# # Rescheduling the attention pair loop: softmax sums and inverse rows move to earlier steps, and the group-norm statistics products move from the maxes PSUM tensor to side

A Trainium2 kernel in raw Bass, reviewed for correctness before it was run.

## The reference

~~~python
import numpy as np
import jax
import jax.numpy as jnp
def _softmax(x, axis=-1):
    return jax.nn.softmax(x, axis=axis)
def _gelu(x):
    return jax.nn.gelu(x, approximate=True)
def _silu(x):
    return jax.nn.silu(x)
def _sigmoid(x):
    return jax.nn.sigmoid(x)
def _layernorm(x, axis=-1, eps=1e-5):
    m = jnp.mean(x, axis=axis, keepdims=True)
    v = jnp.var(x, axis=axis, keepdims=True)
    return (x - m) / jnp.sqrt(v + eps)
def _scatter_add(tgt, idx, src, axis=0):
    return tgt.at[idx].add(src)
def _segment_sum(src, seg, n):
    return jax.ops.segment_sum(src, seg, n)
kernel_name = 'mk_conv_seq_d1_conv_nchw512_1da565'
def setup_inputs(seed: int = 0):
    np.random.seed(seed)
    _w = jnp.asarray
    def _rec_inputs():
        import jax
        import jax.numpy as jnp
        _gk = jax.random.key(seed)
        x = 7.22e-05 + 1 * jax.random.normal(jax.random.fold_in(_gk, 1), (16, 512, 32, 32), jnp.float32)
        return x
    x = _rec_inputs()
    def _L0_conv_setup():
        import jax, jax.numpy as jnp
        import numpy as np
        NUM_HEADS = 8
        NUM_GROUPS = 32
        EPS = 1e-05
        def group_norm(x, w, b):
            B, C, H, W = x.shape
            xg = x.reshape(B, NUM_GROUPS, -1)
            mean = xg.mean(axis=-1, keepdims=True)
            var = xg.var(axis=-1, keepdims=True)
            xg = (xg - mean) * jax.lax.rsqrt(var + EPS)
            return xg.reshape(B, C, H, W) * w[None, :, None, None] + b[None, :, None, None]
        key = jax.random.key(seed)
        ks = jax.random.split(key, 3)
        B, C, H, W = (16, 512, 32, 32)
        x = jax.random.normal(ks[0], (B, C, H, W), dtype=jnp.float32)
        norm_w = jnp.ones((C,), jnp.float32)
        norm_b = jnp.zeros((C,), jnp.float32)
        qkv_w = jax.random.normal(ks[1], (3 * C, C), dtype=jnp.float32) * C ** (-0.5)
        qkv_b = jnp.zeros((3 * C,), jnp.float32)
        proj_w = jax.random.normal(ks[2], (C, C), dtype=jnp.float32) * C ** (-0.5)
        proj_b = jnp.zeros((C,), jnp.float32)
        return {'x': x, 'norm_w': norm_w, 'norm_b': norm_b, 'qkv_w': qkv_w, 'qkv_b': qkv_b, 'proj_w': proj_w, 'proj_b': proj_b}
    _L0_conv_all = _L0_conv_setup()
    _L0_conv_in = {k: v for k, v in _L0_conv_all.items() if k in ('norm_w', 'norm_b', 'qkv_w', 'qkv_b', 'proj_w', 'proj_b', )}
    del _L0_conv_all
    return {
        "x": x,
        "L0_conv_norm_w": _L0_conv_in["norm_w"],
        "L0_conv_norm_b": _L0_conv_in["norm_b"],
        "L0_conv_qkv_w": _L0_conv_in["qkv_w"],
        "L0_conv_qkv_b": _L0_conv_in["qkv_b"],
        "L0_conv_proj_w": _L0_conv_in["proj_w"],
        "L0_conv_proj_b": _L0_conv_in["proj_b"],
    }
def reference(x, L0_conv_norm_w, L0_conv_norm_b, L0_conv_qkv_w, L0_conv_qkv_b, L0_conv_proj_w, L0_conv_proj_b):
    import jax
    import jax.numpy as jnp
    def _L0_conv_ref(x, norm_w, norm_b, qkv_w, qkv_b, proj_w, proj_b):
        import jax, jax.numpy as jnp
        import numpy as np
        NUM_HEADS = 8
        NUM_GROUPS = 32
        EPS = 1e-05
        def group_norm(x, w, b):
            B, C, H, W = x.shape
            xg = x.reshape(B, NUM_GROUPS, -1)
            mean = xg.mean(axis=-1, keepdims=True)
            var = xg.var(axis=-1, keepdims=True)
            xg = (xg - mean) * jax.lax.rsqrt(var + EPS)
            return xg.reshape(B, C, H, W) * w[None, :, None, None] + b[None, :, None, None]
        B, C, H, W = x.shape
        nh, hd = (NUM_HEADS, C // NUM_HEADS)
        L = H * W
        h = group_norm(x, norm_w, norm_b)
        qkv = jnp.einsum('oc,bcl->bol', qkv_w, h.reshape(B, C, L)) + qkv_b[None, :, None]
        qkv = qkv.reshape(B, 3, nh, hd, L)
        qkv = jnp.transpose(qkv, (1, 0, 2, 4, 3))
        q, k, v = (qkv[0], qkv[1], qkv[2])
        scale = hd ** (-0.5)
        attn = jax.nn.softmax(jnp.einsum('bnqd,bnkd->bnqk', q, k) * scale, axis=-1)
        h = jnp.einsum('bnqk,bnkd->bnqd', attn, v)
        h = jnp.transpose(h, (0, 1, 3, 2)).reshape(B, C, L)
        h = jnp.einsum('oc,bcl->bol', proj_w, h) + proj_b[None, :, None]
        return h.reshape(B, C, H, W) + x
    def _gn(v, G=32, eps=1e-5):
        B_, C_, H_, W_ = v.shape
        g = v.reshape(B_, G, C_ // G, H_, W_)
        m = jnp.mean(g, axis=(2, 3, 4), keepdims=True)
        s = jnp.var(g, axis=(2, 3, 4), keepdims=True)
        return ((g - m) / jnp.sqrt(s + eps)).reshape(v.shape)
    def _ln_c(v, eps=1e-6):
        m = jnp.mean(v, axis=1, keepdims=True)
        s = jnp.var(v, axis=1, keepdims=True)
        return (v - m) / jnp.sqrt(s + eps)
    def _ln_t(v, eps=1e-5):
        m = jnp.mean(v, axis=-1, keepdims=True)
        s = jnp.var(v, axis=-1, keepdims=True)
        return (v - m) / jnp.sqrt(s + eps)
    def _to_tokens(v):
        B_, C_, H_, W_ = v.shape
        return v.reshape(B_, C_, H_ * W_).transpose(0, 2, 1)
    def _from_tokens(t, like):
        B_, C_, H_, W_ = like.shape
        return t.transpose(0, 2, 1).reshape(B_, C_, H_, W_)
    x = _L0_conv_ref(x, L0_conv_norm_w, L0_conv_norm_b, L0_conv_qkv_w, L0_conv_qkv_b, L0_conv_proj_w, L0_conv_proj_b)
    return x
_drawn_inputs = setup_inputs
def setup_inputs(seed=0):
    import zlib
    import numpy as np
    out = dict(_drawn_inputs(seed))
    spreads = {'L0_conv_norm_w': (1.0, 0.2),
     'L0_conv_norm_b': (0.0, 0.1),
     'L0_conv_qkv_b': (0.0, 0.1),
     'L0_conv_proj_b': (0.0, 0.1)}
    factors = {}
    for name, (base, spread) in spreads.items():
        noise = np.random.default_rng([zlib.crc32(name.encode()), seed]).standard_normal(out[name].shape)
        drawn = base * np.exp(spread * noise) if base else spread * noise
        out[name] = jnp.asarray(drawn.astype(out[name].dtype))
    for name, factor in factors.items():
        out[name] = (out[name] * factor).astype(out[name].dtype)
    return out
~~~

## The kernel before

This version passed the check below.

Parts that the change does not touch are left out, as marked.

~~~python
from contextlib import ExitStack
import numpy as np
import concourse.bass as bass
from concourse import mybir
ALU = mybir.AluOpType
ACT = mybir.ActivationFunctionType
AX_X = mybir.AxisListType.X
F32 = mybir.dt.float32
F16 = mybir.dt.float16
P = 128
GROUPS = 32
EPS = 1e-5
TINY = 1e-30
P_SHIFT = 6.0 * float(np.log(2.0))
M_SCALE = 64.0
INV_SCALE = 4096.0
def ds(start, size):
    return bass.ds(start, size)
def build_attention_block(nc, x, norm_w, norm_b, qkv_w, qkv_b, proj_w, proj_b, ident_in, group_in, out):
    B, C, H, W = x.shape
    L = H * W
    HEADS = 8
    D = C // HEADS
    CT = C // P
    LT = L // P
    PAIRS = HEADS // 2
    T = B * PAIRS
    HALF = L // 2
    UNITS = LT
    ROWS = 3 * C + C
    RT = ROWS // P
    SCALE = float(D) ** -0.5
    assert D == 64 and HALF == 512 and CT == 4 and LT == 8 and PAIRS == CT
    Q0, Q1, K0, K1, V0, V1, O0, O1 = range(8)
    def side_uses(t):
        return 6 + 6 * t if isinstance(t, int) and t < PAIRS else 8 * t - 2
    EARLY_TILE = {3: 1, 4: 3, 5: 5, 6: 6}
    LATE_TILE = {2: 0, 3: 2, 4: 4, 6: 7}
    x_tiles = x.rearrange("b (t p) h w -> (b t) p (h w)", p=P)
    out_tiles = out.rearrange("b (t p) h w -> (b t) p (h w)", p=P)
    value_rows = nc.dram_tensor("value_rows", [2, C], F32, kind="Internal").ap()
    with ExitStack() as ctx:
        def sb(name, shape, dt=F32):
            return ctx.enter_context(nc.sbuf_tensor(name, shape, dt))
        def sem(name):
            return ctx.enter_context(nc.semaphore(name))
        def sems(name):
            return [sem(f"{name}{i}") for i in range(2)]
        w_hi = sb("w_hi", [P, CT, ROWS], F16)
        w_lo = sb("w_lo", [P, CT, ROWS], F16)
        h_hi = sb("h_hi", [P, 2 * CT, L], F16)
        h_lo = sb("h_lo", [P, 2 * CT, L], F16)
        o_hi = sb("o_hi", [P, 2 * PAIRS, L], F16)
        o_lo = sb("o_lo", [P, 2 * PAIRS, L], F16)
        x_norm = sb("x_norm", [P, L])
        x_res = [sb(f"x_res{i}", [P, HALF]) for i in range(2)]
        y_tile = [sb(f"y_tile{i}", [P, HALF]) for i in range(2)]
        qk_full = [sb(f"qk_full{i}", [P, HALF]) for i in range(2)]
        qk = sb("qk", [P, 2, 2, L], F16)
# ... lines 60 to 76 left out
        ident16 = sb("ident16", [P, P], F16)
        group_mean = sb("group_mean", [P, P])
        ones = sb("ones", [P, 2])
        neg_max = [sb(f"neg_max{i}", [P, LT]) for i in range(2)]
# ... lines 81 to 95 left out
        stats = sb("stats", [P, 2, 6])
        mean_var = sb("mean_var", [P, 2])
        g_mean = sb("g_mean", [P, 1])
        dev = sb("dev", [P, 1])
        dev2 = sb("dev2", [P, 1])
        spread = sb("spread", [P, 1])
        var_eps = sb("var_eps", [P, 1])
        rstd = sb("rstd", [P, 1])
        minus_half = sb("minus_half", [P, 1])
# ... lines 105 to 109 left out
        NORM_W, NORM_B, V_BIAS, V_SCALE = range(4)
        score = [ctx.enter_context(nc.psum_tensor(f"score{i}", [P, 2, HALF], F32)) for i in range(2)]
        maxes = ctx.enter_context(nc.psum_tensor("maxes", [P, L], F32))
        pv = ctx.enter_context(nc.psum_tensor("pv", [P, HALF], F32))
        side = ctx.enter_context(nc.psum_tensor("side", [P, HALF], F32))
# ... lines 115 to 194 left out
        LAST_USES = side_uses(T - 1) + 2
        @block.sync
        def _(sp):
# ... lines 198 to 205 left out
            sp.dma_start(ident[:], ident_in).then_inc(s_setup_in, 16)
            sp.dma_start(group_mean[:], group_in).then_inc(s_setup_in, 16)
            qkv_rows = qkv_w.rearrange("(t p) c -> p t c", p=P)
            sp.dma_start(row_homes[0].rearrange("p (t c) -> p t c", c=C), qkv_rows[:, 0:8, :]).then_inc(s_w_in, 16)
# ... lines 210 to 253 left out
            load_values(0)
            def pair(t, before, after, qkv, norm, proj):
                g = 2 * t
                if before:
                    wait_passed(s_exp, UNITS * g)
                load_scores(1)
                if before:
                    wait_passed(s_pfree, 4 + UNITS * g)
                load_values(1)
                if norm:
                    wait_passed(s_hlo, t + CT + 1)
                    load_x(t + CT + 1)
# ... lines 266 to 269 left out
                if after:
                    wait_passed(s_qklo, 2 + 4 * (t + 2))
                    wait_passed(s_exp, UNITS * (g + 1))
                    load_scores(0)
                wait_passed(s_olo, t + 1)
                wait_passed(s_ohi, t + 1)
                shift(g, 0)
                if after:
                    wait_passed(s_vlo, 2 * (t + 2))
                    wait_passed(s_pfree, 4 + UNITS * (g + 1))
                    load_values(0)
                if proj:
                    store(t)
            def flush():
                shift(HEADS * B - 1, 1)
                with sp.Fori(T, T + PAIRS) as t:
                    load_residual(t)
                    store(t)
            steps(sp, pair, flush)
            for i in range(2):
                sp.wait_ge(s_out[i], 16 + 16 * T)
        @block.tensor
        def _(pe):
            pe.wait_ge(s_setup_in, 16 * 6)
            for t in range(RT):
                pe.wait_ge(s_wrow, t + 1)
                if t >= 2:
                    pe.wait_ge(s_wlo, t - 1)
                for c in range(CT):
                    mm = pe.transpose(score[t % 2][:, 0, c * P : (c + 1) * P], w_row(t)[:, c * P : (c + 1) * P], ident[:])
                mm.then_inc(s_wt, 1)
            pe.wait_ge(s_wlo, RT)
            pe.wait_ge(s_consts, 1)
            def group_product(m):
                pe.wait_ge(s_stats, m + 1)
                pe.matmul(maxes[:, 0:1], group_mean[:], mean_var[:, 0:1], start=True, stop=True).then_inc(s_gmean, 1)
            def group_spread(m):
                pe.wait_ge(s_spread, m + 1)
                pe.matmul(maxes[:, 1:2], group_mean[:], spread[:], start=True, stop=True).then_inc(s_gvar, 1)
            for m in range(CT + 1):
                group_product(m)
                group_spread(m)
            def half_of_products(w0, rhs_hi, rhs_lo, slot, qh, part):
                cols = slice(qh * HALF, (qh + 1) * HALF)
                for c in range(2 * part, 2 * part + 2):
                    r_hi, r_lo = (r[:, ds(slot + c, 1), cols].rearrange("p a l -> p (a l)") for r in (rhs_hi, rhs_lo))
                    pe.matmul(side[:], w_hi[:, c, ds(w0, P)], r_hi, start=(c == 0), stop=False)
                    pe.matmul(side[:], w_hi[:, c, ds(w0, P)], r_lo, start=False, stop=False)
                    mm = pe.matmul(side[:], w_lo[:, c, ds(w0, P)], r_hi, start=False, stop=(c == CT - 1))
                return mm
            def value_products(pair_of, slot, vh, part):
                for lt in range(4 * vh + 2 * part, 4 * vh + 2 * part + 2):
                    dst = side[:, (lt % 4) * P : (lt % 4 + 1) * P]
                    for c in range(CT):
                        hh, hl = (h[:, ds(slot + c, 1), lt * P : (lt + 1) * P].rearrange("p a l -> p (a l)") for h in (h_hi, h_lo))
                        wh, wl = (w[:, c, ds(2 * C + P * pair_of, P)] for w in (w_hi, w_lo))
                        pe.matmul(dst, hh, wh, start=(c == 0), stop=False)
                        pe.matmul(dst, hh, wl, start=False, stop=False)
                        mm = pe.matmul(dst, hl, wh, start=False, stop=(c == CT - 1))
                return mm
            def side_product(uses, target, group, part):
                if part == 0:
                    pe.wait_ge(s_side_free, uses + group + 1)
                slot = CT * ((target // CT) % 2) if isinstance(target, int) else CT * ((target >> 2) & 1)
                of = target % CT if isinstance(target, int) else target & 3
                if group in (V0, V1):
                    mm = value_products(of, slot, group - V0, part)
                elif group in (O0, O1):
                    mm = half_of_products(3 * C + P * of, o_hi, o_lo, slot, group - O0, part)
                else:
                    mm = half_of_products((C if group >= K0 else 0) + P * of, h_hi, h_lo, slot, group % 2, part)
                if part == 1:
                    mm.then_inc(s_side_full, 1)
            def max_tile(g, par, t):
                if t == 0:
                    pe.wait_ge(s_load_a[par], 64 * (g // 2 + 1) if isinstance(g, int) else 64 * (g >> 1) + 64)
                else:
                    pe.wait_ge(s_maxed, LT * g + t)
                for half in range(2):
                    mm = pe.matmul(maxes[:, half * HALF : (half + 1) * HALF], q_a[par][:, t * P : (t + 1) * P],
                                   k_a[par][:, half * HALF : (half + 1) * HALF], start=True, stop=True)
                mm.then_inc(s_max, 1)
            def max_rows(g, par):
                pe.wait_ge(s_mcols, g + 1)
                for t in range(LT):
                    mm = pe.matmul(maxes[0:2, t * P : (t + 1) * P], neg_max_parts[par][:, t, :], ident16[:], start=True, stop=True)
                mm.then_inc(s_mrow, 1)
            def scores(t, par, j):
                g = 2 * t + par
                qh, kp = divmod(j, 4)
                if j == 0:
                    pe.wait_ge(s_load_b[par], 32 * (t + 1))
                    pe.wait_ge(s_mrows, g + 1)
                pe.wait_ge(s_free[j % 2], UNITS // 2 * g + j // 2 + 1)
                cols = slice(qh * HALF, (qh + 1) * HALF)
                for i in range(2):
                    keys = slice((2 * kp + i) * P, (2 * kp + i + 1) * P)
                    pe.matmul(score[j % 2][:, i, :], k_a[par][:, keys], q_a[par][:, cols], start=True, stop=False)
                    mm = pe.matmul(score[j % 2][:, i, :], k_b[par][0 : D + 2, keys], q_b[par][0 : D + 2, cols], start=False, stop=True)
                mm.then_inc(s_full[j % 2], 1)
            def values(g, par, j):
                kp = j % 4
                if j == 0:
                    pe.wait_ge(s_load_v[par], 16 * (g // 2 + 1) if isinstance(g, int) else 16 * (g >> 1) + 16)
                if kp == 0 and not (isinstance(g, int) and g == 0 and j == 0):
                    pe.wait_ge(s_oraw, 2 * g + j // 4)
                pe.wait_ge(s_plo, 4 + UNITS * g + j + 1)
                for i in range(2):
                    v = v_head[par][:, 2 * kp + i, :]
# ... lines 379 to 381 left out
            def softmax_sums(g, par):
                pe.wait_ge(s_acc, 2 * (g + 1))
                for t in range(LT):
                    mm = pe.matmul(maxes[:, 8 + t : 9 + t], key_sums[2 * par + t // 4][:, (t % 4) * P : (t % 4 + 1) * P], ones[:, 0:1],
                                   start=True, stop=True)
                mm.then_inc(s_z, 1)
            def inverse_rows(g):
                pe.wait_ge(s_invparts, g + 1)
                for t in range(LT):
                    for part in range(2):
                        mm = pe.matmul(maxes[:, t * P : (t + 1) * P], inv_parts[:, part, t : t + 1].to_broadcast([P, P]), ident16[:],
                                       start=(part == 0), stop=(part == 1))
                mm.then_inc(s_invrow, 1)
            pe.wait_ge(s_hlo, CT)
            for group in range(6):
                for part in range(2):
                    side_product(0, 0, group, part)
            pe.wait_ge(s_hlo, CT + 1)
            for t in range(LT):
                max_tile(0, 0, t)
            max_rows(0, 0)
            def pair(t, before, after, qkv, norm, proj):
                for par in range(2):
                    g = 2 * t + par
                    previous = before or par == 1
                    following = after or par == 0
                    for j in range(UNITS):
                        scores(t, par, j)
                        if j == 0 and par == 1 and norm:
                            group_product(t + CT + 1)
                        if j == 1 and par == 1 and norm:
                            group_spread(t + CT + 1)
                        if j >= 2:
                            values(g, par, j - 2)
                        elif previous:
                            values(g - 1, 1 - par, UNITS - 2 + j)
                        if j == 2 and previous:
                            inverse_rows(g - 1)
                        if following and j in EARLY_TILE:
                            max_tile(g + 1, 1 - par, EARLY_TILE[j])
                        if j == UNITS - 1 and following:
                            max_rows(g + 1, 1 - par)
                        group = (UNITS * par + j) // 2
                        if group in (Q0, V0) and j == 0 and qkv:
                            pe.wait_ge(s_hlo, CT * ((t + 1) >> 2) + CT)
                            pe.sem_inc(s_passed["pe"], 1)
                        if group < O0 and qkv:
                            side_product(side_uses(t), t + 1, group, j % 2)
                        if group >= O0 and proj:
                            if group == O0 and j % 2 == 0:
                                pe.wait_ge(s_olo, 1 + t)
                                pe.wait_ge(s_ohi, 1 + t)
                            side_projection(t, group, j % 2, qkv)
                        if following and j in LATE_TILE:
                            if LATE_TILE[j] == 0 and previous:
                                pe.wait_ge(s_denom, g)
                            max_tile(g + 1, 1 - par, LATE_TILE[j])
                        if j == 1 and par == 1 and norm:
                            pe.wait_ge(s_vareps, t + CT + 2)
                        if j == 1 and previous:
                            softmax_sums(g - 1, 1 - par)
            def side_projection(t, group, part, after_qkv):
                uses = proj_uses(t, after_qkv) - O0
                side_product(uses, t - PAIRS, group, part)
            def flush():
                g = HEADS * B - 1
                for j in range(2):
                    values(g, 1, UNITS - 2 + j)
                softmax_sums(g, 1)
                inverse_rows(g)
                pe.wait_ge(s_olo, 1 + T)
                pe.wait_ge(s_ohi, 1 + T)
                with pe.Fori(0, CT) as c:
                    for group in (O0, O1):
                        for part in range(2):
                            side_product(LAST_USES + 2 * c - O0, T - PAIRS + c, group, part)
            steps(pe, pair, flush)
        @block.scalar
        def _(act):
            for i in range(2):
                act.sem_inc(s_free[i], 1)
            act.sem_inc(s_side_free, 1)
            for t in range(RT):
                act.wait_ge(s_wt, t + 1)
                act.activation(w_hi[:, :, t * P : (t + 1) * P], score[t % 2][:, 0, :].rearrange("p (c r) -> p c r", c=CT),
                               ACT.Copy).then_inc(s_whi, 1)
            def slot_of(m):
                return ds(m % (2 * CT) if isinstance(m, int) else m & (2 * CT - 1), 1)
            def normed_high(m):
                act.wait_ge(s_xnorm, m + 1)
# ... lines 472 to 475 left out
            def side_out(uses, target, group):
                act.wait_ge(s_side_full, uses + group + 1)
                if group in (V0, V1):
                    vh = group - V0
                    if not (isinstance(target, int) and target == 0):
                        act.wait_ge(s_load_v[1], 16 * target)
                    act.activation(v_new[:, :, 4 * vh : 4 * vh + 4, 0:D], side[:].rearrange("p (t n d) -> p n t d", t=4, n=2),
                                   ACT.Copy).then_inc(s_vhi, 1)
                    return
                of = target % CT if isinstance(target, int) else target & 3
                column = ds((PAIRS if group >= K0 else 0) + of, 1)
                act.wait_ge(s_qklo, 4 * target + group + 1)
                act.sem_inc(s_passed["act"], 1)
                act.activation(qk_full[group % 2][:], side[:], ACT.Identity, bias=qk_bias[:, column],
                               scale=qk_scale[:, column]).then_inc(s_qkfull, 1)
                act.wait_ge(s_qkfull, 4 * target + group + 1)
                act.sem_inc(s_side_free, 1)
            def projected(uses, t, qh):
                act.wait_ge(s_side_full, uses + qh + 1)
                act.wait_ge(s_out[qh], 16 + 16 * (t - PAIRS))
                act.sem_inc(s_passed["act"], 1)
                r = 3 * CT + (t % CT if isinstance(t, int) else t & 3)
                act.activation(y_tile[qh][:], side[:], ACT.Identity, bias=bias[:, ds(r, 1)], scale=row_scale[:, ds(r, 1)]).then_inc(s_y, 1)
                act.wait_ge(s_y, 2 * (t - PAIRS) + qh + 1)
                act.sem_inc(s_side_free, 1)
            def exponentials(t, par, j):
                g = 2 * t + par
                u = UNITS * g + j
                act.wait_ge(s_full[j % 2], UNITS // 2 * g + j // 2 + 1)
                act.wait_ge(s_plo, u + 1)
                act.wait_ge(s_keysum, u + 1)
# ... lines 507 to 510 left out
                act.activation(p_hi[j % 4], prob[j % 4], ACT.Copy).then_inc(s_phi, 1)
            def max_rows(g, par):
                act.wait_ge(s_mrow, g + 1)
                act.activation(q_b[par][D : D + 2, :], maxes[0:2, :], ACT.Copy).then_inc(s_mrows, 1)
            def output(g, qh):
                act.wait_ge(s_pfree, 4 + 4 * (2 * g + qh + 1))
                act.wait_ge(s_oshift[qh], 32 * g + 32)
                act.activation(o_raw[qh][:], pv[:], ACT.Copy).then_inc(s_oraw, 1)
            def denominators(g, par):
                act.wait_ge(s_invrow, g + 1)
                if par == 0:
                    act.wait_ge(s_omul, g // 2 + 1 if isinstance(g, int) else (g >> 1) + 1)
                r = slice(D * par, D * par + D)
                act.activation(denom[r, :], maxes[r, :], ACT.Copy, scale=1.0 / INV_SCALE).then_inc(s_denom, 1)
            def output_high(q):
                act.wait_ge(s_omul, 1 + q + 1)
                act.sem_inc(s_passed["act"], 1)
                act.activation(o_hi[:, slot_of(q), :].rearrange("p a l -> p (a l)"), o_sum, ACT.Copy).then_inc(s_ohi, 1)
            for group in range(6):
                side_out(0, 0, group)
            max_rows(0, 0)
            def pair(t, before, after, qkv, norm, proj):
                for par in range(2):
                    g = 2 * t + par
                    previous = before or par == 1
                    following = after or par == 0
                    for j in range(UNITS):
                        exponentials(t, par, j)
                        if j == 1 and previous:
                            output(g - 1, 1)
                        if j == 2 and previous:
                            denominators(g - 1, 1 - par)
                        if j == 5:
                            output(g, 0)
                        if par == 0 and j == 5 and before:
                            output_high(t - 1)
                        if par == 1 and j == 3 and norm:
                            normed_high(t + CT + 1)
                        if j == UNITS - 1 and following:
                            max_rows(g + 1, 1 - par)
                        group = (UNITS * par + j) // 2
                        if j % 2 == 1:
                            if group < O0 and qkv:
                                side_out(side_uses(t), t + 1, group)
                            if group >= O0 and proj:
                                projected(proj_uses(t, qkv), t, group - O0)
            def flush():
                g = HEADS * B - 1
                output(g, 1)
                denominators(g, 1)
                output_high(T - 1)
                with act.Fori(0, CT) as c:
# ... lines 563 to 566 left out
        def _(dve):
# ... lines 568 to 583 left out
            def fold(t, bias_row, scale_row):
                link(dve.tensor_tensor_reduce(denom[:, 0:C], w_row(t), rows[:, bias_row, :], 1.0, 0.0,
                                              ALU.mult, ALU.add, bias_w[:, t : t + 1]))
                link(dve.tensor_tensor(w_row(t), w_row(t), rows[:, scale_row, :], ALU.mult))
                link(dve.tensor_reduce(row_max[:, t : t + 1], w_row(t), AX_X, ALU.max, apply_absolute_value=True))
            def scale_rows(t0, t1, with_bias):
                r = slice(t0, t1)
                link(dve.tensor_tensor(bias[:, r], bias_w[:, r], bias_in[:, r], ALU.add))
                if with_bias:
                    link(dve.tensor_scalar(bias_abs[:, r], bias[:, r], -1.0, None, ALU.mult))
                    link(dve.tensor_tensor(bias_abs[:, r], bias_abs[:, r], bias[:, r], ALU.max))
                    link(dve.tensor_tensor(row_max[:, r], row_max[:, r], bias_abs[:, r], ALU.max))
                link(dve.tensor_scalar(row_scale[:, r], row_max[:, r], TINY, None, ALU.max))
                link(dve.reciprocal(row_inv[:, r], row_scale[:, r]))
            def low_rows(t):
# ... lines 599 to 601 left out
            def split_rows(t0, t1):
                for t in range(t0, t1):
                    dve.tensor_scalar(w_row(t), w_row(t), row_inv[:, t : t + 1], None, ALU.mult).then_inc(s_wrow, 1)
                    if t > t0:
                        low_rows(t - 1)
                low_rows(t1 - 1)
            for t in range(3 * CT):
                fold(t, NORM_B, NORM_W)
            scale_rows(0, 2 * CT, True)
            scale_rows(2 * CT, 3 * CT, False)
            dve.sem_inc(s_vscale, 1)
            link(dve.tensor_tensor(qk_scale[:, 0:PAIRS], row_scale[:, 0:PAIRS], row_scale[:, PAIRS : 2 * PAIRS], ALU.mult))
            link(dve.memset(qk_scale[:, PAIRS:], 1.0))
            link(dve.tensor_tensor(qk_bias[:, 0:PAIRS], bias[:, 0:PAIRS], row_scale[:, PAIRS : 2 * PAIRS], ALU.mult))
            link(dve.tensor_tensor(qk_bias[:, PAIRS:], bias[:, PAIRS : 2 * PAIRS], row_inv[:, PAIRS : 2 * PAIRS], ALU.mult))
            split_rows(0, 3 * CT)
            dve.wait_ge(s_vscale_in, 32)
            for t in range(3 * CT, RT):
                fold(t, V_BIAS, V_SCALE)
            scale_rows(3 * CT, RT, False)
            split_rows(3 * CT, RT)
            def statistics(m):
                dve.wait_ge(s_xn, 16 * (m + 1))
                for half in range(2):
                    dve.bn_stats(stats[:, half, :], x_norm[:, half * HALF : (half + 1) * HALF]).then_inc(s_bn, 1)
                dve.wait_ge(s_bn, 2 * (m + 1))
                dve.sem_inc(s_passed["dve"], 1)
                dve.bn_aggr(mean_var[:], stats[:].rearrange("p a s -> p (a s)")).then_inc(s_stats, 1)
            def spreads(m):
                dve.wait_ge(s_gmean, m + 1)
                dve.tensor_copy(g_mean[:], maxes[:, 0:1]).then_inc(s_dve, 1)
                dve.wait_ge(s_dve, 3 * m + 1)
                dve.tensor_tensor(dev[:], mean_var[:, 0:1], g_mean[:], ALU.subtract).then_inc(s_dve, 1)
                dve.wait_ge(s_dve, 3 * m + 2)
                dve.tensor_tensor(dev2[:], dev[:], dev[:], ALU.mult).then_inc(s_dve, 1)
                dve.wait_ge(s_dve, 3 * m + 3)
                dve.tensor_tensor(spread[:], dev2[:], mean_var[:, 1:2], ALU.add).then_inc(s_spread, 1)
            def variance(m):
                dve.wait_ge(s_gvar, m + 1)
                dve.tensor_scalar(var_eps[:], maxes[:, 1:2], EPS, None, ALU.add).then_inc(s_vareps, 1)
            def normalise(m):
                dve.wait_ge(s_rstd, m + 1)
                dve.tensor_scalar(x_norm[:], x_norm[:], g_mean[:], rstd[:], ALU.subtract, ALU.mult).then_inc(s_xnorm, 1)
            for m in range(CT + 1):
                statistics(m)
                spreads(m)
                variance(m)
                normalise(m)
            def side_low(target, group):
                if group in (V0, V1):
                    vh = group - V0
                    new = v_new[:, :, 4 * vh : 4 * vh + 4, :]
                    dve.wait_ge(s_vhi, 2 * target + vh + 1)
                    dve.tensor_tensor(new[:, :, :, D : 2 * D], side[:].rearrange("p (t n d) -> p n t d", t=4, n=2),
                                      new[:, :, :, 0:D], ALU.subtract).then_inc(s_vlo, 1)
                    dve.wait_ge(s_vlo, 2 * target + vh + 1)
                    dve.sem_inc(s_side_free, 1)
                    return
                cols = slice((group % 2) * HALF, (group % 2 + 1) * HALF)
                hi, lo = (qk[:, part, group // K0, cols] for part in range(2))
                if group == Q0 and not (isinstance(target, int) and target == 0):
# ... lines 663 to 668 left out
            def add_residual(t, qh):
                dve.wait_ge(s_y, 2 * (t - PAIRS) + qh + 1)
                dve.wait_ge(s_res[qh], 16 * (t - PAIRS) + 16)
                dve.tensor_tensor(y_tile[qh][:], y_tile[qh][:], x_res[qh][:], ALU.add).then_inc(s_yx, 1)
            def reduce_max(g, par, t):
                dve.wait_ge(s_max, LT * g + t + 1)
                dve.tensor_reduce(neg_max[par][:, t : t + 1], maxes[:], AX_X, ALU.max, negate=True).then_inc(s_maxed, 1)
                if t == LT - 1:
                    dve.wait_ge(s_maxed, LT * (g + 1))
                    dve.tensor_scalar(neg_max_scaled[:], neg_max[par][:], 1.0 / M_SCALE, None, ALU.mult).then_inc(s_mscaled, 1)
                    dve.wait_ge(s_mscaled, g + 1)
                    dve.tensor_copy(neg_max_parts[par][:, :, 0], neg_max_scaled[:]).then_inc(s_mhi, 1)
# ... lines 681 to 685 left out
                dve.wait_ge(s_pfree, u + 1)
                dve.tensor_tensor(p_lo[j % 4], prob[j % 4], p_hi[j % 4], ALU.subtract).then_inc(s_plo, 1)
            def inverses(g):
                dve.wait_ge(s_z, 2 + g + 1)
                dve.reciprocal(inv[:], maxes[:, 8 : 8 + LT]).then_inc(s_inv, 1)
                dve.wait_ge(s_inv, g + 1)
                dve.tensor_scalar(inv_scaled[:], inv[:], INV_SCALE, None, ALU.mult).then_inc(s_inv_scaled, 1)
                dve.wait_ge(s_inv_scaled, g + 1)
                dve.tensor_copy(inv_parts[:, 0, :], inv_scaled[:]).then_inc(s_invhi, 1)
                dve.wait_ge(s_invhi, g + 1)
                dve.tensor_tensor(inv_parts[:, 1, :], inv_scaled[:], inv_parts[:, 0, :], ALU.subtract).then_inc(s_invparts, 1)
            for group in range(6):
                side_low(0, group)
            for t in range(LT):
                reduce_max(0, 0, t)
            def pair(t, before, after, qkv, norm, proj):
                for par in range(2):
                    g = 2 * t + par
                    previous = before or par == 1
                    following = after or par == 0
                    for j in range(UNITS):
                        if norm and par == 1:
                            if j == 0:
                                spreads(t + CT + 1)
                            if j == 1:
                                variance(t + CT + 1)
                            if j == 3:
                                normalise(t + CT + 1)
                        if j == 2 and previous:
                            inverses(g - 1)
                        if following and j in EARLY_TILE:
                            reduce_max(g + 1, 1 - par, EARLY_TILE[j])
                        low_probabilities(UNITS * g + j, j)
                        if norm and par == 0 and j == 7:
                            statistics(t + CT + 1)
                        group = (UNITS * par + j) // 2
                        if j % 2 == 1:
                            if group < O0 and qkv:
                                side_low(t + 1, group)
                            if group >= O0 and proj:
                                add_residual(t, group - O0)
                        if following and j in LATE_TILE:
                            reduce_max(g + 1, 1 - par, LATE_TILE[j])
            def flush():
                inverses(HEADS * B - 1)
                with dve.Fori(T, T + PAIRS) as t:
                    for qh in range(2):
                        add_residual(t, qh)
            steps(dve, pair, flush)
        @block.gpsimd
        def _(pool):
            pool.sem_inc(s_pfree, 4)
            pool.sem_inc(s_z, 2)
            pool.sem_inc(s_keysum, 4)
            for i in range(2):
                pool.sem_inc(s_oshift[i], 32)
                pool.sem_inc(s_out[i], 16)
            pool.sem_inc(s_omul, 1)
            pool.sem_inc(s_ohi, 1)
            pool.sem_inc(s_olo, 1)
            def slot_of(m):
                return ds(m % (2 * CT) if isinstance(m, int) else m & (2 * CT - 1), 1)
            def inverse_spread(m):
                pool.wait_ge(s_vareps, m + 1)
                pool.tensor_tensor(rstd[:], var_eps[:], minus_half[:], ALU.pow).then_inc(s_rstd, 1)
            def normed_low(m):
                pool.wait_ge(s_hhi, m + 1)
# ... lines 753 to 758 left out
            ADDS = 7
            def add_keys(g, par, j):
                i, kp = divmod(j, 4)
                w = 2 * g + i
                acc, pr = key_sums[2 * par + i], prob[j % 4]
                pool.wait_ge(s_exp, UNITS * g + j + 1)
                if kp == 0:
                    if i == 0:
                        pool.wait_ge(s_z, g + 1)
                    pool.tensor_tensor(acc[:], pr[:, 0, :], pr[:, 1, :], ALU.add).then_inc(s_pool, 1)
                    pool.wait_ge(s_pool, ADDS * w + 1)
                else:
                    for k in range(2):
                        pool.tensor_tensor(acc[:], acc[:], pr[:, k, :], ALU.add).then_inc(s_pool, 1)
                        pool.wait_ge(s_pool, ADDS * w + 2 * kp + k)
                pool.sem_inc(s_keysum, 1)
                if kp == 3:
                    pool.sem_inc(s_acc, 1)
            def merge(q):
                for qh in range(2):
                    pool.wait_ge(s_oshift[qh], 32 + 64 * (q + 1))
                pool.tensor_tensor(o_sum, o_sum, o_part, ALU.add).then_inc(s_oadd, 1)
            def divide(q):
                pool.wait_ge(s_oadd, q + 1)
                pool.wait_ge(s_denom, 2 * (q + 1))
                pool.tensor_tensor(o_sum, o_sum, denom[:], ALU.mult).then_inc(s_omul, 1)
            def output_low(q):
                pool.wait_ge(s_ohi, 1 + q + 1)
                hi, lo = (o[:, slot_of(q), :].rearrange("p a l -> p (a l)") for o in (o_hi, o_lo))
                pool.tensor_tensor(lo, o_sum, hi, ALU.subtract).then_inc(s_olo, 1)
            def pair(t, before, after, qkv, norm, proj):
                for par in range(2):
                    g = 2 * t + par
                    for j in range(UNITS):
                        add_keys(g, par, j)
                        if par == 0 and before:
# ... lines 795 to 798 left out
                            if j == 6:
                                output_low(t - 1)
                        if par == 1 and norm:
                            if j == 2:
                                inverse_spread(t + CT + 1)
# ... lines 804 to 810 left out
_INS = ["x", "L0_conv_norm_w", "L0_conv_norm_b", "L0_conv_qkv_w", "L0_conv_qkv_b", "L0_conv_proj_w", "L0_conv_proj_b"]
def kernel(**inputs):
# ... lines 813 to 823 left out
    for name in _INS + list(constants):
        a = _np.ascontiguousarray(inputs[name] if name in inputs else constants[name])
        arrays[f"in_{name}"] = a
        args.append(nc.dram_tensor(f"in_{name}", a.shape, _mybir.dt.from_np(a.dtype), kind="ExternalInput").ap())
    y = nc.dram_tensor("out_y", inputs["x"].shape, _mybir.dt.float32, kind="ExternalOutput").ap()
# ... lines 829 to 832 left out
~~~

## The change

The change shortens the critical path at the start of each head. The last head's softmax sums and inverse rows are produced one step earlier, so the next head's row-maximum tiles can begin earlier in step 2 and run in a more even order. To free the `maxes` banks for this, the two tiny group-norm products of the following tile are written to columns 0 and 1 of `side`. They sit between two uses of that bank, guarded by `s_side_free`, `s_dve` and `s_vareps`.

~~~diff
--- before.py
+++ after.py
@@ -33,10 +33,10 @@
     assert D == 64 and HALF == 512 and CT == 4 and LT == 8 and PAIRS == CT
     Q0, Q1, K0, K1, V0, V1, O0, O1 = range(8)
     def side_uses(t):
         return 6 + 6 * t if isinstance(t, int) and t < PAIRS else 8 * t - 2
-    EARLY_TILE = {3: 1, 4: 3, 5: 5, 6: 6}
-    LATE_TILE = {2: 0, 3: 2, 4: 4, 6: 7}
+    EARLY_TILE = {2: 0, 3: 1, 4: 3, 5: 4, 6: 6}
+    LATE_TILE = {3: 2, 5: 5, 6: 7}
     x_tiles = x.rearrange("b (t p) h w -> (b t) p (h w)", p=P)
     out_tiles = out.rearrange("b (t p) h w -> (b t) p (h w)", p=P)
     value_rows = nc.dram_tensor("value_rows", [2, C], F32, kind="Internal").ap()
     with ExitStack() as ctx:
@@ -301,12 +301,12 @@
             pe.wait_ge(s_wlo, RT)
             pe.wait_ge(s_consts, 1)
             def group_product(m):
                 pe.wait_ge(s_stats, m + 1)
-                pe.matmul(maxes[:, 0:1], group_mean[:], mean_var[:, 0:1], start=True, stop=True).then_inc(s_gmean, 1)
+                pe.matmul(side[:, 0:1], group_mean[:], mean_var[:, 0:1], start=True, stop=True).then_inc(s_gmean, 1)
             def group_spread(m):
                 pe.wait_ge(s_spread, m + 1)
-                pe.matmul(maxes[:, 1:2], group_mean[:], spread[:], start=True, stop=True).then_inc(s_gvar, 1)
+                pe.matmul(side[:, 1:2], group_mean[:], spread[:], start=True, stop=True).then_inc(s_gvar, 1)
             for m in range(CT + 1):
                 group_product(m)
                 group_spread(m)
             def half_of_products(w0, rhs_hi, rhs_lo, slot, qh, part):
@@ -405,24 +405,33 @@
                     g = 2 * t + par
                     previous = before or par == 1
                     following = after or par == 0
                     for j in range(UNITS):
-                        scores(t, par, j)
-                        if j == 0 and par == 1 and norm:
-                            group_product(t + CT + 1)
-                        if j == 1 and par == 1 and norm:
-                            group_spread(t + CT + 1)
-                        if j >= 2:
-                            values(g, par, j - 2)
-                        elif previous:
-                            values(g - 1, 1 - par, UNITS - 2 + j)
-                        if j == 2 and previous:
+                        if j == 0:
+                            if previous:
+                                values(g - 1, 1 - par, UNITS - 2)
+                            scores(t, par, j)
+                        else:
+                            scores(t, par, j)
+                            if j >= 2:
+                                values(g, par, j - 2)
+                            elif previous:
+                                values(g - 1, 1 - par, UNITS - 1)
+                        if j == 1 and previous:
                             inverse_rows(g - 1)
+                        group = (UNITS * par + j) // 2
+                        if norm and group in (V0, V1) and j % 2 == 0:
+                            pe.wait_ge(s_side_free, side_uses(t) + group + 1)
+                            (group_product if group == V0 else group_spread)(t + CT + 1)
                         if following and j in EARLY_TILE:
+                            if EARLY_TILE[j] == 0 and previous:
+                                pe.wait_ge(s_denom, g)
                             max_tile(g + 1, 1 - par, EARLY_TILE[j])
-                        if j == UNITS - 1 and following:
-                            max_rows(g + 1, 1 - par)
-                        group = (UNITS * par + j) // 2
+                        if norm and group in (V0, V1) and j % 2 == 0:
+                            if group == V0:
+                                pe.wait_ge(s_dve, 3 * (t + CT + 1) + 1)
+                            else:
+                                pe.wait_ge(s_vareps, t + CT + 2)
                         if group in (Q0, V0) and j == 0 and qkv:
                             pe.wait_ge(s_hlo, CT * ((t + 1) >> 2) + CT)
                             pe.sem_inc(s_passed["pe"], 1)
                         if group < O0 and qkv:
@@ -432,14 +441,12 @@
                                 pe.wait_ge(s_olo, 1 + t)
                                 pe.wait_ge(s_ohi, 1 + t)
                             side_projection(t, group, j % 2, qkv)
                         if following and j in LATE_TILE:
-                            if LATE_TILE[j] == 0 and previous:
-                                pe.wait_ge(s_denom, g)
                             max_tile(g + 1, 1 - par, LATE_TILE[j])
-                        if j == 1 and par == 1 and norm:
-                            pe.wait_ge(s_vareps, t + CT + 2)
-                        if j == 1 and previous:
+                        if j == UNITS - 1 and following:
+                            max_rows(g + 1, 1 - par)
+                        if j == 0 and previous:
                             softmax_sums(g - 1, 1 - par)
             def side_projection(t, group, part, after_qkv):
                 uses = proj_uses(t, after_qkv) - O0
                 side_product(uses, t - PAIRS, group, part)
@@ -537,9 +544,9 @@
                     for j in range(UNITS):
                         exponentials(t, par, j)
                         if j == 1 and previous:
                             output(g - 1, 1)
-                        if j == 2 and previous:
+                        if j == 1 and previous:
                             denominators(g - 1, 1 - par)
                         if j == 5:
                             output(g, 0)
                         if par == 0 and j == 5 and before:
@@ -628,18 +635,18 @@
                 dve.sem_inc(s_passed["dve"], 1)
                 dve.bn_aggr(mean_var[:], stats[:].rearrange("p a s -> p (a s)")).then_inc(s_stats, 1)
             def spreads(m):
                 dve.wait_ge(s_gmean, m + 1)
-                dve.tensor_copy(g_mean[:], maxes[:, 0:1]).then_inc(s_dve, 1)
+                dve.tensor_copy(g_mean[:], side[:, 0:1]).then_inc(s_dve, 1)
                 dve.wait_ge(s_dve, 3 * m + 1)
                 dve.tensor_tensor(dev[:], mean_var[:, 0:1], g_mean[:], ALU.subtract).then_inc(s_dve, 1)
                 dve.wait_ge(s_dve, 3 * m + 2)
                 dve.tensor_tensor(dev2[:], dev[:], dev[:], ALU.mult).then_inc(s_dve, 1)
                 dve.wait_ge(s_dve, 3 * m + 3)
                 dve.tensor_tensor(spread[:], dev2[:], mean_var[:, 1:2], ALU.add).then_inc(s_spread, 1)
             def variance(m):
                 dve.wait_ge(s_gvar, m + 1)
-                dve.tensor_scalar(var_eps[:], maxes[:, 1:2], EPS, None, ALU.add).then_inc(s_vareps, 1)
+                dve.tensor_scalar(var_eps[:], side[:, 1:2], EPS, None, ALU.add).then_inc(s_vareps, 1)
             def normalise(m):
                 dve.wait_ge(s_rstd, m + 1)
                 dve.tensor_scalar(x_norm[:], x_norm[:], g_mean[:], rstd[:], ALU.subtract, ALU.mult).then_inc(s_xnorm, 1)
             for m in range(CT + 1):
@@ -703,30 +710,29 @@
                     g = 2 * t + par
                     previous = before or par == 1
                     following = after or par == 0
                     for j in range(UNITS):
-                        if norm and par == 1:
-                            if j == 0:
-                                spreads(t + CT + 1)
-                            if j == 1:
-                                variance(t + CT + 1)
-                            if j == 3:
-                                normalise(t + CT + 1)
-                        if j == 2 and previous:
+                        if norm and par == 1 and j == 0:
+                            spreads(t + CT + 1)
+                        if j == 1 and previous:
                             inverses(g - 1)
+                        if norm and par == 1 and j == 2:
+                            variance(t + CT + 1)
                         if following and j in EARLY_TILE:
                             reduce_max(g + 1, 1 - par, EARLY_TILE[j])
                         low_probabilities(UNITS * g + j, j)
-                        if norm and par == 0 and j == 7:
-                            statistics(t + CT + 1)
+                        if following and j in LATE_TILE:
+                            reduce_max(g + 1, 1 - par, LATE_TILE[j])
                         group = (UNITS * par + j) // 2
                         if j % 2 == 1:
                             if group < O0 and qkv:
                                 side_low(t + 1, group)
                             if group >= O0 and proj:
                                 add_residual(t, group - O0)
-                        if following and j in LATE_TILE:
-                            reduce_max(g + 1, 1 - par, LATE_TILE[j])
+                        if norm and par == 0 and j == 7:
+                            statistics(t + CT + 1)
+                        if norm and par == 1 and j == 3:
+                            normalise(t + CT + 1)
             def flush():
                 inverses(HEADS * B - 1)
                 with dve.Fori(T, T + PAIRS) as t:
                     for qh in range(2):
~~~

## The check

The check is the build for the chip, then a run in the instruction-level simulator with its race detector on. The run must end, and the outputs must be finite and agree with the reference within bounds. The ways it can end:

A. it passes
B. a data race: two accesses to the same memory (SBUF, PSUM or DRAM) that nothing orders, a PSUM bank conflict among them
C. a semaphore race: a wait that different increments can meet, or an increment or clear that is not ordered with a wait and can change what the wait sees
D. deadlock or hang: instructions wait on each other for ever, whether the build finds the cycle, the simulator stops, or the run times out
E. NaN or inf turns up in an output or on the way
F. wrong values: finite, but they differ from the reference by more than the check allows
G. a read of memory that was never written or still holds another tile's data, or an access out of bounds
H. the build refuses the kernel: no space, an operand or instruction that the hardware rules do not allow, or a check of the builder such as low-precision accumulation
I. the chip stops the program with an error

## The review, before the run

**Tile schedule.** The merged order of `EARLY_TILE` and `LATE_TILE` is 0 (j=2), 1 and 2 (j=3), 3 (j=4), 4 and 5 (j=5), 6 and 7 (j=6). Each tile appears once, in order, on both PE and VectorE, so the `s_maxed` and `s_max` counts hold. `max_rows` stays at j=7, after tile 7.

**`maxes` in the loop.**
- `softmax_sums(g-1)` now ends j=0. `scores(t, par, 0)` has already waited for `s_mrows >= g+1`, so ScalarE has finished reading rows 0:2.
- `inverse_rows` waits for `s_invparts`, which follows VectorE's reciprocal of columns 8:16.
- Tile 0 waits for `s_denom >= g`, so ScalarE's `denominators` read is done. Safe.

**Deadlock.**
- At j=1, ScalarE's `denominators` needs `inverse_rows`. That needs VectorE's `inverses` at j=1, which needs `softmax_sums` at the end of PE's j=0. That in turn needs only the previous head's key sums.
- At par=1, j=0, PE waits for `s_dve` from `spreads`, which VectorE runs before its probabilities. `spreads` needs only `group_product`, which PE has already issued.
- At j=2, `variance` precedes the tile 0 reduction on VectorE, and `group_spread` precedes tile 0 on PE.
- `values(g-1, .., 6)` ahead of `scores` needs only old probabilities. No cycle found.

**`side` in the loop.**
- Before `group_product`, PE waits for `side_uses(t) + 4 + 1`. With the initial increment, that means every use through K1 has been drained.
- `s_dve` gets three increments per tile, so `3 * (t + CT + 1) + 1` is exactly the copy out of column 0. V0 starts after it.
- Before `group_spread`, the wait is `side_uses(t) + 6`, so V0 has been drained. `s_vareps >= t + CT + 2` covers the read of column 1 before V1 starts.
- `start=True` on the small products clears the written bits of the bank, but no accumulation is open there at either point. Safe.

**`side` in the prologue.** This deserves the least trust. `for m in range(CT + 1)` issues five pairs of products, m = 0..4.
- Between rounds, `s_stats >= m+1` orders the next product after VectorE's `variance` of the round before. Within a round, `s_spread` orders column 1 after the copy of column 0.
- After m=4 there is no next round. PE goes on to `pe.wait_ge(s_hlo, CT)`, which is 4. GpSimd's `normed_low` for tiles 0..3 meets it, and it says nothing of tile 4.
- `side_product(0, 0, 0, 0)` then waits for `s_side_free >= 1`, met by ScalarE's opening `act.sem_inc(s_side_free, 1)`.
- Its first matmul, `pe.matmul(side[:], ..., start=(c == 0), ...)`, overwrites all 512 columns.
- Meanwhile `variance(4)` on VectorE waits for `s_gvar >= 5`, which the last `group_spread` raises, and reads `side[:, 1:2]`. PE never waits for `s_vareps >= 5` before the Q0 product.

When these products lived in `maxes`, the later `pe.wait_ge(s_hlo, CT + 1)` ordered that read before the first `max_tile`. The move leaves that wait after all six side products, too late for `side`. The read and the write share bytes, bank and quadrants. The Trainium skill's PSUM page says such access by two engines is not arbitrated and raises a collision. If PE wins, `var_eps` for tile 4 holds a partial Q product.

The missing edge is a wait for `s_vareps >= CT + 1` (or `s_hlo >= CT + 1`) before the first prologue side product.

**Build and numerics.** Shapes, dtypes and the bank count (4 + 2 + 1 + 1) are unchanged. PE gains one register expression.

Chances: A 5%, B 87%, C 2%, D 2%, E 1%, F 2%, G 0.4%, H 0.5%, I 0.1%.

Forecast: B

## The result

The version failed with a data race.

~~~text
PsumBankConflict: PSUM bank conflict (core 0): DVE READ(side) and the earlier PE WRITE(side) both use PSUM bank 7, partitions 0-31, and nothing orders them: the earlier instruction is PE instruction #86 and engine DVE is only synchronized with PE instructions through #74. Two engines may not access one 2048-byte PSUM bank within the same 32-partition quadrant at the same time, reads included and whether or not their bytes overlap (here partitions 0-127 on PE and 0-127 on DVE): the bank is one single-ported RAM per partition and the hardware does not arbitrate. On trn2 the NEFF runs to completion and NRT reports TRAINIUM_NC_ERROR_TYPE_PSUM_COLLISION (NRT_EXEC_COMPLETED_WITH_ERR, code 1004), a colliding read can return corrupted data and a colliding Activation or DVE write is mostly dropped; measured for every pairing of a PE write, an Activation read or write and a DVE read or write in one block, clean across quadrants and across banks. Order the two with a semaphore wait, or put them on different banks. (neuron-cc's scheduler fences such pairs, in a pass concourse does not run; Tile serializes the accesses to each PSUM bank.)
Prior Instruction I-736 :  PE Matmult out=[dt.float32@side_set:[[512, 128], [1, 512]]] in=[dt.float16@h_hi_set+3072:[[8192, 128], [1, 512]], dt.float16@w_lo_set+6144:[[8192, 128], [1, 128]]] start_tensor_calc=False stop_tensor_calc=True tile_size=(128, 128) tile_position=(0, 0)  update:S[s_side_full]++1
Current Instruction I-7556 : DVE TensorScalarPtr wait:S[s_gvar]>=5 out=[dt.float32@var_eps_set:[[1, 128], [1, 1]]] in=[dt.float32@side_set+1:[[512, 128], [1, 1]], 0.00001] op0=AluOpType.add reverse0=False op1=AluOpType.bypass reverse1=False apply_transpose=False is_tensor_scalar_addr=False is_scalar_tensor_tensor=False is_tensor_tensor_scan=False negate_second_output=False  update:S[s_vareps]++1
~~~

## The repair

A later version passed the same check. Against the failing version:

~~~diff
--- before.py
+++ after.py
@@ -303,18 +303,19 @@
             def group_product(m):
                 pe.wait_ge(s_stats, m + 1)
                 pe.matmul(side[:, 0:1], group_mean[:], mean_var[:, 0:1], start=True, stop=True).then_inc(s_gmean, 1)
             def group_spread(m):
                 pe.wait_ge(s_spread, m + 1)
                 pe.matmul(side[:, 1:2], group_mean[:], spread[:], start=True, stop=True).then_inc(s_gvar, 1)
             for m in range(CT + 1):
                 group_product(m)
                 group_spread(m)
+            pe.wait_ge(s_vareps, CT + 1)
             def half_of_products(w0, rhs_hi, rhs_lo, slot, qh, part):
                 cols = slice(qh * HALF, (qh + 1) * HALF)
                 for c in range(2 * part, 2 * part + 2):
                     r_hi, r_lo = (r[:, ds(slot + c, 1), cols].rearrange("p a l -> p (a l)") for r in (rhs_hi, rhs_lo))
                     pe.matmul(side[:], w_hi[:, c, ds(w0, P)], r_hi, start=(c == 0), stop=False)
                     pe.matmul(side[:], w_hi[:, c, ds(w0, P)], r_lo, start=False, stop=False)
                     mm = pe.matmul(side[:], w_lo[:, c, ds(w0, P)], r_hi, start=False, stop=(c == CT - 1))
                 return mm
             def value_products(pair_of, slot, vh, part):
@@ -545,28 +546,28 @@
                         exponentials(t, par, j)
                         if j == 1 and previous:
                             output(g - 1, 1)
                         if j == 1 and previous:
                             denominators(g - 1, 1 - par)
                         if j == 5:
                             output(g, 0)
                         if par == 0 and j == 5 and before:
                             output_high(t - 1)
-                        if par == 1 and j == 3 and norm:
-                            normed_high(t + CT + 1)
                         if j == UNITS - 1 and following:
                             max_rows(g + 1, 1 - par)
                         group = (UNITS * par + j) // 2
                         if j % 2 == 1:
                             if group < O0 and qkv:
                                 side_out(side_uses(t), t + 1, group)
                             if group >= O0 and proj:
                                 projected(proj_uses(t, qkv), t, group - O0)
+                        if par == 1 and j == 3 and norm:
+                            normed_high(t + CT + 1)
             def flush():
                 g = HEADS * B - 1
                 output(g, 1)
                 denominators(g, 1)
                 output_high(T - 1)
                 with act.Fori(0, CT) as c:
                     for qh in range(2):
                         projected(LAST_USES + 2 * c, T + c, qh)
             steps(act, pair, flush)
~~~

## Which parts matter

Each of these was run through the same check:

- only the part of the repair at lines 312 to 312 (from `def half_of_products(w0, rhs_hi, rhs_lo, slot, qh, part):`) of the failing version: deadlocked ("DeadlockException: Deadlock detected! / simulate(): machine quiescent with 23 timeline(s) still parked — deadlock: /   core 0 I-124: parked on SemWait { wait: SyncWait { sync_type: semaphore, id: 129, ant_name: Some("s_vlo"), wait_mode: sem_ge_imm, wait_value: Some(4), wait_reg: None }, receive_overhead_ns: 0 }")
- only the part of the repair at lines 554 to 555 (from `if par == 1 and j == 3 and norm:`) of the failing version: failed with a data race, as before
- only the part of the repair at lines 564 to 564 (from `def flush():`) of the failing version: failed with a data race, as before
- the repair without its part at lines 312 to 312 (from `def half_of_products(w0, rhs_hi, rhs_lo, slot, qh, part):`) of the failing version: failed with a data race, as before
- the repair without its part at lines 554 to 555 (from `if par == 1 and j == 3 and norm:`) of the failing version: deadlocked ("DeadlockException: Deadlock detected! / simulate(): machine quiescent with 23 timeline(s) still parked — deadlock: /   core 0 I-124: parked on SemWait { wait: SyncWait { sync_type: semaphore, id: 129, ant_name: Some("s_vlo"), wait_mode: sem_ge_imm, wait_value: Some(4), wait_reg: None }, receive_overhead_ns: 0 }")
- the repair without its part at lines 564 to 564 (from `def flush():`) of the failing version: deadlocked ("DeadlockException: Deadlock detected! / simulate(): machine quiescent with 47 timeline(s) still parked — deadlock: /   core 0 I-1345: parked on DeviceAcquire { device: Engine { engine: PE, component: WAIT_STAGE }, role: OTHER, parts: DeviceParts { mask: 65535, mode: 0 } }")

## Why

**The fault.** In the prologue, `for m in range(CT + 1)` issues five pairs of group-norm products, now into `side[:, 0:1]` and `side[:, 1:2]`. Within the loop, `pe.wait_ge(s_stats, m + 1)` orders each round after the previous round's VectorE read. After round m=4 no such wait follows before Q0.

PE then passes `pe.wait_ge(s_hlo, CT)`, which asks only for tiles 0 to 3. It passes `pe.wait_ge(s_side_free, uses + group + 1)` with the value 1, met by ScalarE's opening increment. The Q0 product then overwrites all of `side[:]`. `variance(4)` reads `side[:, 1:2]` after `s_gvar >= 5`, and nothing makes PE wait for that read.

**The message.** The reader waits for `s_gvar` at 5 and reads `side_set+1`, so it is `variance(4)`. The writer has `h_hi` offset 3072 (c=3, first half), `w_lo` offset 6144 (c=3, row 0) and increments `s_side_full`. It is therefore the last matmul of Q0.

The numbers agree. 16 row tiles times 4 transposes plus 10 group products make 74, and Q0's 4 times 3 matmuls end at 86. VectorE knows PE only through the last `group_spread`.

With the products in `maxes`, the first later writer was `max_tile`, behind `pe.wait_ge(s_hlo, CT + 1)`. Moving them to `side` left that wait after all the prologue side products.

**The repair.** `pe.wait_ge(s_vareps, CT + 1)` cures the race. The fifth `s_vareps` increment is the completion of the racing read itself, and Q0 now stands behind it. Without this line the race returns as before.

**A second fault.** With only that line, the run deadlocks. The change also moved VectorE's `normalise` to the end of j=3. At par=1, j=3 the group is (8+3)//2 = 5, which is V1.
- ScalarE runs `normed_high`, which waits for `s_xnorm`, and then `side_out` for V1, which raises `s_vhi`.
- VectorE runs `side_low` for V1, which waits for `s_vhi`, and then `normalise`, which raises `s_xnorm`.

At t=0, ScalarE needs `s_xnorm` at 6 and the prologue gave 5. VectorE needs `s_vhi` at 4 and has at most 3. Each engine stands before the increment that the other needs. Before the change, `normalise` came ahead of `side_low`, so there was no cycle.

The printed waiter on `s_vlo` at 4 fits: the fourth increment belongs to the blocked `side_low(1, V1)`, and SP's `wait_passed(s_vlo, 2 * (t + 2))` asks for 4 at t=0.

The other two parts of the repair are one move: `normed_high` goes behind `side_out`. That breaks the cycle. Leaving the old call in place gives the same deadlock. Dropping the new call also deadlocks, at a different place. Neither part affects the race.

**Not settled.** Only one parked timeline is printed per deadlock, so the two-engine cycle is read from the code. It takes `norm` and `qkv` to be true at t=0, and `steps` is left out. Which wait starves when `normed_high` is missing is not shown. Restoring the old place of `normalise` instead was not run.

## On a chip

The hazard is real there too, though whether the two accesses meet depends on timing that nothing shown measures. The Trainium skill's PSUM page says that a PE write and a VectorE read on one bank and quadrant at the same time are not arbitrated, raise a collision error and can return corrupted data; by the code, a late read would also take a Q product in place of tile 4's variance. The deadlock behind the race is made of plain semaphore waits in the code, so it should hang a chip too, though nothing shown measures that.

## The review in hindsight

The forecast and the place were right: `variance(4)` against the Q0 product on `side`. The deciding step was to ask what orders the last round, after which no further `s_stats` wait comes before Q0. The review then saw that `pe.wait_ge(s_hlo, CT)` covers tiles 0 to 3 only, and that the wait which used to protect the read now stands too late.

There is one real flaw. Under deadlock the review wrote "No cycle found." It had walked j=0, j=1 and j=2, but not j=3, where the diff moves `normalise(t + CT + 1)` from the head of the step to behind `side_low`. It does not mention this move.

Listing ScalarE's and VectorE's order at par=1, j=3 would have shown it. `normed_high` stands before `side_out` on one engine, and `side_low` stands before `normalise` on the other, with `s_xnorm` and `s_vhi` crossing between them. The race comes first, so the forecast stands, but a fix built on the review's single missing wait would have hung, as the run with only that line shows.

## What to carry to other kernels

When scratch results move to another PSUM bank, find the next writer of the new bank after the last trip of every loop, the prologue included. A wait that protected the old bank may now come too late. When an instruction moves within a step on one engine, write out the order of waits and increments on every engine that shares its semaphores in that step. A first reported fault can hide a second one, so go on checking after the first is found.
